# A change to a kernel

A Trainium2 kernel in Tile for eight cores. Each change is traced through the code before it is run; then its result is given, and at the end why.

## The inputs

From the reference program:

~~~python
kernel_name = 'mk_adaln_d1_jaxref_r8_06623f'
~~~

The reference program's inputs, by name, type and shape, before any split over the cores:

~~~text
L0_attn_x: bfloat16 [1, 1024, 256]
L0_attn_norm_w: bfloat16 [256]
L0_attn_wq: bfloat16 [2048, 256]
L0_attn_wk: bfloat16 [2048, 256]
L0_attn_wv: bfloat16 [2048, 256]
L0_attn_wo: bfloat16 [256, 2048]
L0_attn_qA: bfloat16 [16, 256]
L0_attn_qB: bfloat16 [2048, 16]
L0_attn_kA: bfloat16 [16, 256]
L0_attn_kB: bfloat16 [2048, 16]
L0_attn_vA: bfloat16 [16, 256]
L0_attn_vB: bfloat16 [2048, 16]
L0_attn_oA: bfloat16 [16, 2048]
L0_attn_oB: bfloat16 [256, 16]
L0_ffn_gate_w: bfloat16 [8, 256]
L0_ffn_w1: bfloat16 [8, 256, 176]
L0_ffn_w3: bfloat16 [8, 256, 176]
L0_ffn_w2: bfloat16 [8, 176, 256]
L0_ffn_sw1: bfloat16 [256, 352]
L0_ffn_sw3: bfloat16 [256, 352]
L0_ffn_sw2: bfloat16 [352, 256]
L0_c: bfloat16 [1, 256]
L0_wmod: bfloat16 [256, 1536]
~~~

## The kernel

This version passes the check below.

~~~python
import math
import ml_dtypes
import numpy as np
from concourse import bass, mybir
dt = mybir.dt
BF = dt.bfloat16
HF = dt.float16
F32 = dt.float32
ALU = mybir.AluOpType
AF = mybir.ActivationFunctionType
AX = mybir.AxisListType
ALL = ("core_a", "core_b", "hbm")
L = 1024
NT = 8
D = 256
NE, I, SI = 8, 176, 352
EI = NE * I
FI = EI + SI
NCH = 14
NWARM = 13
def input_shard_spec():
    return {
        "L0_attn_x": (None, ALL, None),
        "L0_attn_wq": (ALL, None),
        "L0_attn_wk": (ALL, None),
        "L0_attn_wv": (ALL, None),
        "L0_attn_wo": (None, ALL),
        "L0_attn_qB": (ALL, None),
        "L0_attn_kB": (ALL, None),
        "L0_attn_vB": (ALL, None),
        "L0_attn_oA": (None, ALL),
    }
def _tables():
    theta = (1.0 / 10000.0 ** (np.arange(64, dtype=np.float32) / 64)).astype(np.float32)
    ang = (np.arange(L, dtype=np.float32)[None, :] * theta[:, None]).astype(np.float32)
    rope = np.stack([np.cos(ang), np.sin(ang), -np.sin(ang)], 1)
    rope = np.concatenate([rope, rope], 0)
    p = (np.arange(128) % 64)[:, None]
    c = np.arange(128)[None, :]
    mask = np.where((c <= p + 64) & (c >= p + 1), 0.0, -1e30)
    mask0 = np.where(c >= 64, mask, -1e30)
    b = ml_dtypes.bfloat16
    small = np.concatenate([np.eye(128), mask, mask0], 1).astype(b)
    small = np.concatenate([small.view(np.uint16), np.eye(128).astype(np.float16).view(np.uint16)], 1).view(b)
    sel = np.repeat(np.eye(NE), I, axis=1)
    return rope.astype(np.float16), small, sel.astype(b)
def kernel(tc, ins, outs):
    nc = tc.nc
    out = outs[0]
    g = {k.replace("L0_", "").replace("attn_", "").replace("ffn_", ""): v for k, v in ins.items()}
    rope_np, small_np, sel_np = _tables()
    rope_d = nc.inline_tensor(rope_np, name="rope_tab")
    small_d = nc.inline_tensor(small_np, name="small_tab")
    sel_d = nc.inline_tensor(sel_np, name="sel_tab")
    groups = [list(range(8))]
    from contextlib import ExitStack
    with ExitStack() as st:
        cp = st.enter_context(tc.sbuf_pool(name="cp", bufs=1))
        wk2 = st.enter_context(tc.sbuf_pool(name="wk2", bufs=2))
        wk4 = st.enter_context(tc.sbuf_pool(name="wk4", bufs=5))
        pst = ExitStack()
        ps = pst.enter_context(tc.psum_pool(name="ps", bufs=1))
        def bank(nm):
            return ps.tile([128, 512], F32, name=nm)
        pairs = [ps.tile([128, 2, 512], F32, name=f"s{k}") for k in range(2)]
        def pair(k):
            return pairs[k]
        man = ExitStack()
        man.enter_context(tc.manual_schedule())
        xt = cp.tile([128, D], BF, name="xt")
        ct = cp.tile([128, 2], BF, name="ct")
        wmv = g["wmod"].rearrange("(p k) n -> p k n", k=2)
        wmA = cp.tile([128, 2, 512], BF, name="wmA")
        small = cp.tile([128, 512], BF, name="small")
        ident = small[:, 0:128]
        masks = small[:, 128:384]
        ident16 = small[:, 384:512].bitcast(HF)
        wqkv = cp.tile([128, 3, 2, 256], BF, name="wqkv")
        la = cp.tile([16, 4, 256], BF, name="la")
        lb = cp.tile([128, 8, 16], BF, name="lb")
        nw = cp.tile([128, 2], BF, name="nw")
        wo = cp.tile([128, 2, 256], BF, name="wo")
        wmG = cp.tile([128, 2, 2, 256], BF, name="wmG")
        wmB = cp.tile([128, 2, 512], BF, name="wmB")
        rope = cp.tile([128, 3, L], HF, name="rope")
        gw = cp.tile([8, 256], BF, name="gw")
        sel = cp.tile([128, EI], BF, name="sel")
        gates = cp.tile([128, 128], BF, name="gates")
        w1 = cp.tile([128, 2, FI], BF, name="w1")
        w3 = cp.tile([128, 2, FI], BF, name="w3")
        w2 = cp.tile([128, NCH, 256], BF, name="w2")
        v_al = cp.tile([128, NT, 256], HF, name="v_al")
        v_sh = cp.tile([128, NT, 256], HF, name="v_sh")
        kr = cp.tile([128, 2, 64 + L], HF, name="kr")
        mhalf = cp.tile([128, 1], F32, name="mhalf")
        warm = cp.tile([128, 256], BF, name="warm")
        scr = cp.tile([128, 2], F32, name="scr")
        def ld_w(eng, i, nm):
            eng.dma_start(out=wqkv[:, i], in_=g[nm].rearrange("(h p) i -> p h i", p=128))
        def ld_la(eng, i, nm):
            eng.dma_start(out=la[:, i, :], in_=g[nm][:, :])
        def ld_lb(eng, i, nm):
            eng.dma_start(out=lb[:, 2 * i : 2 * i + 2, :], in_=g[nm].rearrange("(h p) r -> p h r", p=128))
        nc.vector.memset(warm[:].bitcast(F32), 0.0)
        nc.vector.memset(sel[:].bitcast(F32), 0.0)
        nc.gpsimd.memset(mhalf[:], -0.5)
        nc.scalar.dma_start(out=ct[:], in_=g["c"][0].rearrange("(p k) -> p k", k=2))
        nc.sync.dma_start(out=xt[:], in_=g["x"][0])
        nc.sync.dma_start(out=wmA[:, :, 256:512], in_=wmv[:, :, 256:512])
        nc.sync.dma_start(out=wmA[:, :, 0:256], in_=wmv[:, :, 0:256])
        nc.scalar.activation(scr[:, 0:1], mhalf[:], AF.Tanh)
        nc.sync.dma_start(out=small[:], in_=small_d[:, :])
        ld_lb(nc.gpsimd, 0, "qB")
        ld_lb(nc.gpsimd, 1, "kB")
        ld_la(nc.gpsimd, 0, "qA")
        ld_w(nc.sync, 0, "wq")
        ld_w(nc.sync, 1, "wk")
        ld_w(nc.sync, 2, "wv")
        nc.sync.dma_start(out=wmG[:], in_=wmv.rearrange("p k (a n) -> p k a n", a=2)[:, :, :, 512:768])
        nc.sync.dma_start(out=wo[:], in_=g["wo"].rearrange("(o p) d -> p o d", p=128))
        ld_lb(nc.sync, 3, "oB")
        ld_la(nc.sync, 3, "oA")
        rope_v = rope_d[:, :, :]
        nc.sync.dma_start(out=rope[:, :, 0:512], in_=rope_v[:, :, 0:512])
        h2all = cp.tile([128, 8, 256], HF, name="h2all")
        ag = ExitStack()
        cc = ag.enter_context(tc.collective(replica_groups=groups, shared_outs=[h2all[:]], sems=1))
        nc.vector.memset(v_sh[0:64, 0, :].bitcast(F32), 0.0)
        nc.vector.memset(kr[:, :, 0:64].bitcast(F32), 0.0)
        nc.vector.memset(gates[:].bitcast(F32), 0.0)
        wps = bank("q1")
        wpx = [wps]
        def warm_pe(n):
            for _ in range(n):
                nc.tensor.matmul(wpx[0][:, 0:256], lhsT=warm[:, 0:128], rhs=warm[:, 0:256], start=True, stop=True)
        warm_pe(NWARM)
        def ln_stats(src, nm, between=None):
            bs = cp.tile([128, 6], F32, name="bs" + nm)
            nc.vector.bn_stats(bs[:], src)
            mv = cp.tile([128, 2], F32, name="mv" + nm)
            nc.vector.bn_aggr(mv[:], bs[:])
            rs = cp.tile([128, 1], F32, name="rs" + nm)
            if between:
                between()
            nc.vector.tensor_scalar(rs[:], mv[:, 1:2], 1e-5, None, ALU.add)
            nc.gpsimd.tensor_tensor(rs[:], rs[:], mhalf[:], ALU.pow)
            return mv, rs
        th = cp.tile([128, 2], F32, name="th")
        nc.scalar.activation(th[:], ct[:], AF.Tanh, scale=0.5)
        u32 = cp.tile([128, 2], F32, name="u32")
        mv1, rs1 = ln_stats(xt[:], "1", lambda: nc.vector.scalar_tensor_tensor(u32[:], th[:], 1.0, ct[:], ALU.add, ALU.mult))
        ld_la(nc.gpsimd, 1, "kA")
        nc.gpsimd.dma_start(out=nw[:], in_=g["norm_w"].rearrange("(c p) -> p c", p=128), allow_slow_non_contiguous=True)
        ld_lb(nc.gpsimd, 2, "vB")
        ld_la(nc.gpsimd, 2, "vA")
        u = cp.tile([128, 2, 2], BF, name="u")
        nc.vector.tensor_scalar(u[:, 0, :], u32[:], 0.5, None, ALU.mult)
        ub = cp.tile([128, 4, 128], BF, name="ub")
        nc.vector.tensor_copy(ub[:, 0:2], u[:, 0, :].unsqueeze(2).to_broadcast([128, 2, 128]))
        sx = [bank("x0"), bank("x1")]
        m_ca, m_sa = bank("q0")[:, 0:256], sx[1][:, 0:256]
        for m, off in ((m_ca, 256), (m_sa, 0)):
            for k in range(2):
                nc.tensor.matmul(m, lhsT=ub[:, k, :], rhs=wmA[:, k, off : off + 256], start=k == 0, stop=k == 1)
        xn1 = cp.tile([128, D], F32, name="xn1")
        nc.vector.tensor_scalar(xn1[:], xt[:], mv1[:, 0:1], rs1[:], ALU.subtract, ALU.mult)
        h1a = cp.tile([128, D], F32, name="h1a")
        nc.vector.scalar_tensor_tensor(h1a[:], m_ca, 1.0, xn1[:], ALU.add, ALU.mult)
        h1h = cp.tile([128, D], HF, name="h1h")
        nc.vector.tensor_tensor(h1h[:], h1a[:], m_sa, ALU.add)
        sq = cp.tile([128, D], F32, name="sq")
        ss = cp.tile([128, 1], F32, name="ss")
        nc.scalar.activation(sq[:], h1h[:], AF.Square, scale=1.0 / math.sqrt(D), accum_out=ss[:])
        sp0, sp1 = pair(0), pair(1)
        lbp = sx[0][0:16, :].bitcast(BF).rearrange("p (s d) -> p s d", s=8)
        lbt = cp.tile([16, 8, 128], HF, name="lbt")
        nws = cp.tile([128, 2, 2], F32, name="nws")
        wT = cp.tile([128, 2, 4, 128], HF, name="wT")
        wps2 = [t[:, 0, :].rearrange("p (m d) -> p m d", m=4) for t in (sp0, sp1)]
        def wslots():
            for i in (1, 0):
                for c in range(2):
                    wpv = wps2[c][:, 2 * i : 2 * i + 2, :].rearrange("p a (h d) -> p a h d", h=2)
                    for h in range(2):
                        yield i, c, h, wpv[:, :, h, :]
        for i, c, h, ov in wslots():
            nc.tensor.matmul(ov, lhsT=wqkv[:, i, h, 128 * c : 128 * c + 128], rhs=ident.rearrange("p (a d) -> p a d", a=2), start=i == 1 and h == 0, stop=False)
        for z in range(4):
            nc.tensor.transpose(lbp[:, z, :], lb[:, z, :], ident)
        nc.scalar.activation(lbt[:, 0:4], lbp[:, 0:4], AF.Copy, scale=1.0 / 16)
        wvp = sp0[:, 1, :].rearrange("p (c f) -> p c f", c=2)
        wop = sp1[:, 1, :].rearrange("p (h o f) -> p h o f", h=2, o=2)
        for c in range(2):
            for h in range(2):
                nc.tensor.matmul(wvp[:, c, 128 * h : 128 * h + 128], lhsT=wqkv[:, 2, h, 128 * c : 128 * c + 128], rhs=ident, start=c == 0 and h == 0, stop=False)
        mg_ps = [sx[1][:, 256:512], bank("q1")[:, 0:256]]
        def gain_mm(a, part):
            for q in (2 * part, 2 * part + 1):
                nc.tensor.matmul(mg_ps[a], lhsT=ub[:, q, :], rhs=wmG[:, q % 2, a, :], start=q == 0, stop=q == 3)
        gain_mm(0, 0)
        rr = cp.tile([128, 1], F32, name="rr")
        nc.vector.tensor_scalar(rr[:], ss[:], 1e-6, None, ALU.add)
        nc.gpsimd.tensor_tensor(rr[:], rr[:], mhalf[:], ALU.pow)
        diag = cp.tile([128, 128], HF, name="diag")
        nc.vector.tensor_scalar(diag[:], ident16, rr[:], None, ALU.mult)
        nc.vector.tensor_scalar(nws[:, :, 0], nw[:], 1.0 / math.sqrt(128.0), None, ALU.mult)
        nc.vector.tensor_copy(nws[:, :, 1], nw[:])
        h2p = [bank(f"q{c}")[:, 0:128] for c in range(2)]
        mine = cp.tile([128, 256], HF, name="mine")
        for c in range(2):
            nc.tensor.matmul(h2p[c], lhsT=h1h[:, 128 * c : 128 * c + 128], rhs=diag[:], start=True, stop=True)
        for i, c, h, ov in wslots():
            nc.tensor.matmul(ov, lhsT=la[:, i, 128 * c : 128 * c + 128], rhs=lbt[:, 2 * i + h, :].rearrange("p (a d) -> p a d", a=2), start=False, stop=i == 0 and h == 1)
        nc.vector.tensor_copy(mine[:, 0:128], h2p[0])
        nc.scalar.copy(mine[:, 128:256], h2p[1])
        (r1,) = cc.sems
        cc.remote_dma_broadcast_einops(h2all[:], mine[:], remote_sem=r1, repeat="R p f -> S p R f")
        cc.wait_inc(r1, 16, acquire=[h2all[:]])
        ag.close()
        nc.vector.scalar_tensor_tensor(u[:, 1, :], u32[:], 0.5, u[:, 0, :], ALU.mult, ALU.subtract)
        ag_i = nc.vector.tensor_copy(ub[:, 2:4], u[:, 1, :].unsqueeze(2).to_broadcast([128, 2, 128]))
        for z in range(4, 8):
            nc.tensor.transpose(lbp[:, z, :], lb[:, z, :], ident)
        nc.scalar.activation(wT[:, 0, 2:4, :], wps2[0][:, 2:4, :], AF.Copy, scale=nws[:, 0, 1:2])
        nc.vector.tensor_scalar(wT[:, 1, 2:4, :], wps2[1][:, 2:4, :], nws[:, 1, 1:2], None, ALU.mult)
        nc.scalar.activation(wT[:, 0, 0:2, :], wps2[0][:, 0:2, :], AF.Copy, scale=nws[:, 0, 0:1])
        nc.scalar.activation(lbt[:, 4:8], lbp[:, 4:8], AF.Copy, scale=1.0 / 16)
        nc.vector.tensor_scalar(wT[:, 1, 0:2, :], wps2[1][:, 0:2, :], nws[:, 1, 0:1], None, ALU.mult)
        mg = cp.tile([128, 256], F32, name="mg")
        gt = cp.tile([128, 2, 256], F32, name="gt")
        ga2 = cp.tile([128, 2, 256], F32, name="ga2")
        m_g0, m_g1 = mg_ps
        gain_mm(0, 1)
        gain_mm(1, 0)
        gain_mm(1, 1)
        for h in range(2):
            for o in range(2):
                nc.tensor.matmul(wop[:, h, o, :], lhsT=wo[:, o, 128 * h : 128 * h + 128], rhs=ident, start=h == 0 and o == 0, stop=False)
        h1 = cp.tile([128, D], F32, name="h1")
        nc.vector.tensor_scalar(gt[:, 0], m_g0, 0.0, 0.5, ALU.is_ge, ALU.subtract)
        nc.vector.tensor_tensor(h1[:], h1a[:], m_sa, ALU.add)
        nc.scalar.activation(mg[:], m_g1, AF.Copy, scale=4.0)
        ga = ga2[:, 0]
        nc.vector.scalar_tensor_tensor(ga, m_g0, 4.0, gt[:, 0], ALU.mult, ALU.mult)
        nc.vector.scalar_tensor_tensor(ga, ga, 0.5, gt[:, 0], ALU.max, ALU.mult)
        wvT = cp.tile([128, 2, 256], HF, name="wvT")
        woT = cp.tile([128, 2, 256], HF, name="woT")
        for c in range(2):
            for h in range(2):
                nc.tensor.matmul(wvp[:, c, 128 * h : 128 * h + 128], lhsT=la[:, 2, 128 * c : 128 * c + 128], rhs=lbt[:, 4 + h, :], start=False, stop=c == 1 and h == 1)
        for h in range(2):
            for o in range(2):
                nc.tensor.matmul(wop[:, h, o, :], lhsT=la[:, 3, 128 * h : 128 * h + 128], rhs=lbt[:, 6 + o, :], start=False, stop=h == 1 and o == 1)
        for c in range(2):
            nc.scalar.activation(wvT[:, c, :], wvp[:, c, :], AF.Copy, scale=nws[:, c, 1:2])
        def wo_fold(h):
            nc.vector.tensor_tensor(woT[:, h, :], wop[:, h].rearrange("p o f -> p (o f)"), ga, ALU.mult)
        part = cp.tile([128, NT, 256], HF, name="part")
        T = 256
        warm16 = warm[:].bitcast(HF)
        G = {}
        J = {}
        PC = {"0": (0, 256), "1": (256, 256), "2": (512, 256), "3": (768, 256)}
        def qk_mm(pc, i, bk):
            t0, n = PC[pc]
            r0, nr = t0 // 128, n // 128
            qk = bk[:, 0 : 2 * n].rearrange("p (m t) -> p m t", m=2)
            for m in range(2):
                for c in range(2):
                    nc.tensor.matmul(
                        qk[:, m, :].rearrange("p (r t) -> p r t", t=128),
                        lhsT=wT[:, c, 2 * i + m, :], rhs=h2all[:, r0 : r0 + nr, 128 * c : 128 * c + 128],
                        start=c == 0, stop=c == 1)
            G["p", pc, i] = qk
        def qk_out(pc, i, cpy):
            n = PC[pc][1]
            b = G[pc, i] = wk4.tile([128, 2, n], HF, name=f"qkb{i}{n}")
            cpy(b[:], G["p", pc, i])
        def rope_cos(pc, i, eng):
            t0, n = PC[pc]
            t1 = G["c", pc, i] = wk4.tile([128, 2, n], HF, name=f"t1{i}{n}")
            eng.tensor_tensor(t1[:], G[pc, i][:], rope[:, 0, t0 : t0 + n].unsqueeze(1).to_broadcast([128, 2, n]), ALU.mult)
        def rope_sin(pc, i, eng):
            t0, n = PC[pc]
            t2 = G["s", pc, i] = wk4.tile([128, 2, n], HF, name=f"t2{i}{n}")
            eng.tensor_tensor(t2[:], G[pc, i][:], rope[:, 1:3, t0 : t0 + n], ALU.mult)
        def rope_add(pc, a, eng):
            t0, n = PC[pc]
            eng.tensor_tensor(kr[:, a, 64 + t0 : 64 + t0 + n], G["c", pc, 1][:, a, :], G["s", pc, 1][:, 1 - a, :], ALU.add)
        def v_mm(j0, dst):
            for k in range(2):
                for c in range(2):
                    nc.tensor.matmul(dst[:, 256 * k : 256 * k + 256], lhsT=h2all[:, j0 + k, 128 * c : 128 * c + 128], rhs=wvT[:, c, :], start=c == 0, stop=c == 1)
        def v_out(j0, n, src, eng):
            eng(v_al[:, j0 : j0 + n, :].rearrange("p j f -> p (j f)"), src)
        def v_shift(j0):
            n = 2 if j0 < 6 else 1
            nc.sync.dma_start(out=v_sh[64:128, j0 : j0 + 2, :], in_=v_al[0:64, j0 : j0 + 2, :])
            nc.sync.dma_start(out=v_sh[0:64, j0 + 1 : j0 + 1 + n, :], in_=v_al[64:128, j0 : j0 + n, :])
        def scores(j, s):
            pc, (t0, _) = next((p, v) for p, v in PC.items() if v[0] <= 128 * j < v[0] + v[1])
            t1, t2, to = G["c", pc, 0], G["s", pc, 0], 128 * j - t0
            J[j] = dict(s=s)
            for ph in range(5):
                for sb in range(2):
                    for h in range(2):
                        hs = slice(64 * h, 64 * h + 64)
                        o = s[64 * sb : 64 * sb + 64, h, 0:128]
                        if ph == 0:
                            mk = 128 if (j == 0 and sb == 0) else 0
                            nc.tensor.matmul(o, lhsT=ident[hs, 64 * h : 64 * h + 64], rhs=masks[hs, mk : mk + 128], start=True, stop=False)
                            continue
                        trig, a = divmod(ph - 1, 2)
                        kc = 128 * j + 64 * sb
                        nc.tensor.matmul(
                            o, lhsT=(t1, t2)[trig][hs, a, to + 64 * sb : to + 64 * sb + 64],
                            rhs=kr[hs, a if trig == 0 else 1 - a, kc : kc + 128], start=False, stop=ph == 4)
        def row_max(j):
            J[j]["nm"] = nm = wk4.tile([128, 2], F32, name="nm")
            nc.vector.tensor_reduce(nm[:], J[j]["s"][:, :, 0:128], AX.X, ALU.max, negate=True)
        def exps(j):
            d = J[j]
            d["pb"] = wk4.tile([128, 2, 128], HF, name="pb")
            d["ls"] = wk4.tile([128, 2], F32, name="ls")
            for h in range(2):
                nc.scalar.activation(d["pb"][:, h, :], d["s"][:, h, 0:128], AF.Exp, bias=d["nm"][:, h : h + 1], accum_out=d["ls"][:, h : h + 1])
        def recip(j):
            J[j]["rl"] = wk4.tile([128, 2], F32, name="rl")
            nc.vector.reciprocal(J[j]["rl"][:], J[j]["ls"][:])
        def norm(j, eng):
            d = J[j]
            if eng is nc.gpsimd:
                eng.tensor_tensor(d["pb"][:], d["pb"][:], d["rl"][:].unsqueeze(2).to_broadcast([128, 2, 128]), ALU.mult)
                return
            for h in range(2):
                nc.vector.tensor_scalar(d["pb"][:, h, :], d["pb"][:, h, :], d["rl"][:, h : h + 1], None, ALU.mult)
        def transp(j, bk):
            d = J[j]
            d["pT"] = bk[:, 0:128].bitcast(HF).rearrange("p (h q) -> p h q", h=2)
            for h in range(2):
                nc.tensor.transpose(d["pT"][:, h, :], d["pb"][:, h, :], ident16)
        def transp_out(j, cpy):
            d = J[j]
            d["pTs"] = wk4.tile([128, 2, 128], HF, name="pTs")
            cpy(d["pTs"][:], d["pT"])
        def pv(j, bk):
            d = J[j]
            d["oT"] = oT = bk[:, 0:256].rearrange("p (h q) -> p h q", h=2)
            for h in range(2):
                for sb in range(2):
                    nc.tensor.matmul(oT[:, h, 64 * sb : 64 * sb + 64], lhsT=(v_sh, v_al)[sb][:, j, 128 * h : 128 * h + 128],
                                     rhs=d["pTs"][:, h, 64 * sb : 64 * sb + 64], start=True, stop=True)
        def pv_out(j, cpy):
            d = J[j]
            d["oTs"] = wk4.tile([128, 2, 128], HF, name="oTs")
            cpy(d["oTs"][:], d["oT"])
        def wo_mm(j, bk):
            d = J[j]
            d["o"] = bk[:, 0:256]
            for h in range(2):
                nc.tensor.matmul(d["o"], lhsT=d["oTs"][:, h, :], rhs=woT[:, h, :], start=h == 0, stop=h == 1)
        def wo_out(j, cpy):
            J["last"] = cpy(part[:, j, :], J[j]["o"])
        rl_i = nc.sync.dma_start(out=rope[:, :, 512:L], in_=rope_v[:, :, 512:L])
        tc.add_manual_dep(rl_i.ins, ag_i.ins.name, mybir.DependencyInfo(mybir.DependencyClass.Sync, mybir.DependencyReason.DATA), reason="behind the all-gather")
        nc.sync.dma_start(out=wmB[:], in_=wmv[:, :, 768:1280])
        nc.sync.dma_start(out=gw[:], in_=g["gate_w"][:, :])
        nc.sync.dma_start(out=sel[0:8, :], in_=sel_d[:, :])
        late = []
        for wt, sh in ((w1, "sw1"), (w3, "sw3")):
            late.append((wt[:, :, EI:FI], g[sh].rearrange("(p c) i -> p c i", c=2)))
        late.append((w2[:, 11:13, :], g["sw2"][0:256, :].rearrange("(k p) o -> p k o", p=128)))
        late.append((w2[0:96, 13, :], g["sw2"][256:352, :]))
        w2v = g["w2"].rearrange("e i o -> (e i) o").rearrange("(k p) o -> p k o", p=128)
        late.append((w2[:, 0:6, :], w2v[:, 0:6]))
        late.append((w2[:, 6:11, :], w2v[:, 6:11]))
        for e0 in (0, 4):
            for wt, ex in ((w1, "w1"), (w3, "w3")):
                for c in range(2):
                    late.append((
                        wt[:, c, e0 * I : (e0 + 4) * I].rearrange("p (e i) -> p e i", e=4),
                        g[ex].rearrange("e (p c) i -> p c e i", c=2)[:, c, e0 : e0 + 4],
                    ))
        tail = [late.pop() for _ in range(2)][::-1]
        def load(n):
            for _ in range(n):
                if late:
                    o, i = late.pop(0)
                    nc.sync.dma_start(out=o, in_=i)
        sbc = cp.tile([128, 4], F32, name="sbc")
        gwT = cp.tile([128, 2, 8], F32, name="gwT")
        gbh = cp.tile([128, 256], HF, name="gbh")
        w2g = cp.tile([128, NCH, 256], HF, name="w2g")
        xg = cp.tile([128, D], F32, name="xg")
        xgs = cp.tile([128, 2, D], HF, name="xgs")
        id32 = cp.tile([128, 128], F32, name="id32")
        def fold_gb(eng, a, b, rows=128):
            eng.tensor_tensor(w2g[0:rows, a:b, :], w2[0:rows, a:b, :], gbh[0:rows].unsqueeze(1).to_broadcast([rows, b - a, 256]), ALU.mult)
        ga_t, gb_t = gt[:, 1], ga2[:, 1]
        gain_fold = [
            lambda: nc.gpsimd.tensor_scalar(ga_t, mg[:], 0.0, 0.5, ALU.is_ge, ALU.subtract),
            lambda: nc.gpsimd.tensor_tensor(gb_t, ga_t, mg[:], ALU.mult),
        ]
        def m_bias(bk):
            J["mb"] = bk
            for i, off in enumerate((0, 256)):
                wmb = wmB[:, :, off : off + 256].rearrange("p k (m c) -> p k c m", c=2)
                for c in range(2):
                    for q in range(4):
                        nc.tensor.matmul(
                            bk[:, 2 * i + c : 2 * i + c + 1], lhsT=wmb[:, q % 2, c, :], rhs=u[:, q // 2, q % 2 : q % 2 + 1],
                            start=q == 0, stop=q == 3)
        def bias_out():
            nc.vector.tensor_copy(sbc[:, 0:2], J["mb"][:, 0:2])
            nc.vector.tensor_scalar(sbc[:, 2:4], J["mb"][:, 2:4], 1.0, None, ALU.add)
        def gate_w(bk):
            J["gw"] = bk[:, 0:16].rearrange("p (c e) -> p c e", c=2)
            gwv = gw[:].rearrange("e (m c) -> e c m", c=2)
            for c in range(2):
                nc.tensor.matmul(J["gw"][:, c, :], lhsT=gwv[:, c, :], rhs=small[0:8, 0:8], start=True, stop=True)
        def gate_out():
            nc.vector.tensor_copy(gwT[:], J["gw"])
        plan = """
            gf_0 Kmm_0>q1 woT0 Kmm_2>x0 gf_1 Kev_0 woT1 Qmm_0>q0 Kev_2 Kcos_0 Qmm_2>x1 Ksin_0 Qev_0 Kcos_2 Vmm_0>q1
            Qev_2 kr0_0 Ksin_2@g kr1_0 Kmm_1>x0 Qsin_0 Vev_0 Qcos_0 Qmm_1>q0 vsh_0 Kev_1 Qsin_2 Qcos_2@g sc_0>s0 kr0_2
            Qev_1 Ksin_1 Qmm_3>x1 nm_0 Kcos_1 kr1_2@g Vmm_2>q1 ex_0 Qcos_1 sc_1>s1 kr1_1@g Qsin_1 Qev_3 rl_0 sc_5>s0 kr0_1
            nm_1 no_0@g Vev_2 Kmm_3>x0 nm_5 ex_1 vsh_2 Qcos_3@g Qsin_3 tr_0>q0 Vmm_1>x1 Kev_3@v ex_5 sc_2>s1 rl_1 Kcos_3
            Ksin_3@g Vev_1 sc_4>s0 nm_2 Vmm_3>q1 vsh_1 pT_0 ex_2 rl_5 nm_4 no_1@g pv_0>x0 kr0_3 kr1_3 ex_4 sc_3>s1 rl_2
            oT_0@v no_2@g tr_1>x1 nm_3 Vev_3 sc_7>s0 rl_4 no_5@g pT_1 ex_3 vsh_3 tr_2>q0 no_4 pv_1>x0 tr_4>q1 nm_7
            tr_5>x1 oT_1 pT_2 sc_6>s1 ex_7 rl_3 pT_4 pv_2>x0 pT_5 no_3@g nm_6 pv_4>q0 pv_5>q1 oT_2 wo_0>x1 rl_7 oT_4@v
            ex_6 no_7@g tr_3>x0 oT_5@v wo_2>q0 pT_3 wo_1>q1 pa_0 rl_6 tr_7>x0 pa_2 no_6 wo_4>x1 pa_1 tr_6>q0 pT_7
            pa_4 pv_3>q1 pT_6 pv_7>x0 wo_5>x1 oT_3 oT_7@v pv_6>q0 wo_3>q1 pa_5@v oT_6 wo_7>x0 pa_3 wo_6>x1
            pa_7@v pa_6
        """
        banks = {"s0": pairs[0], "s1": pairs[1]}
        for nm in ("x0", "x1", "q0", "q1"):
            banks[nm] = bank(nm)
        stages = {
            "sc": scores, "nm": row_max, "ex": exps, "rl": recip, "no": norm, "tr": transp, "pT": transp_out, "pv": pv,
            "oT": pv_out, "wo": wo_mm, "pa": wo_out,
        }
        sides = {
            "woT0": lambda: wo_fold(0), "woT1": lambda: wo_fold(1),
        }
        load(8)
        n_sh = 0
        for item in plan.split():
            item, _, bk = item.partition(">")
            item, _, e = item.partition("@")
            eng = nc.gpsimd if e == "g" else nc.vector
            args = [banks[bk]] if bk else []
            if item in sides:
                sides[item](*args)
                continue
            op, ix = item.split("_")
            cpy = {"": nc.vector.tensor_copy if op == "pT" else nc.scalar.copy, "v": nc.vector.tensor_copy, "a": nc.scalar.copy}.get(e)
            if op in ("pT", "oT", "pa"):
                args = [cpy]
            if op == "no":
                args = [eng]
            if op == "gf":
                gain_fold[int(ix)]()
            elif op in stages:
                stages[op](int(ix), *args)
            elif op == "Vmm":
                v_mm(2 * int(ix), *args)
                J["v", ix] = args[0]
            elif op == "Vev":
                v_out(2 * int(ix), 2, J["v", ix][:], cpy)
                v_shift(2 * int(ix))
                n_sh += 1
                load((1, 0, 1, 99)[n_sh - 1])
            elif op == "vsh":
                pass
            elif op[:2] == "kr":
                rope_add(ix, int(op[2]), eng)
            else:
                {"mm": qk_mm, "ev": qk_out, "cos": rope_cos, "sin": rope_sin}[op[1:]](
                    ix, int(op[0] == "K"), *(args if op[1:] == "mm" else [cpy] if op[1:] == "ev" else [eng]))
        for o, i in tail:
            tl_i = nc.sync.dma_start(out=o, in_=i)
            tc.add_manual_dep(tl_i.ins, J["last"].ins.name, mybir.DependencyInfo(mybir.DependencyClass.Sync, mybir.DependencyReason.DATA), reason="behind the exchange")
        recv = cp.tile([128, 8, 256], HF, name="recv")
        with tc.collective(replica_groups=groups, shared_outs=[recv[:]], sems=1) as cc:
            (r1,) = cc.sems
            cc.remote_dma_broadcast_einops(recv[:], part[:], remote_sem=r1, rearrange="R p S f -> S p R f")
            cc.wait_inc(r1, 16, acquire=[recv[:]])
        pst.close()
        pm = st.enter_context(tc.psum_pool(name="pm", bufs=1))
        def pb1(k):
            return pm.tile([128, 512], F32, name=f"b{k}")
        nc.scalar.activation(scr[:, 1:2], part[:, 7, 255:256], AF.Silu)
        m_bias(pb1(2))
        gate_w(pb1(3))
        nc.gpsimd.tensor_tensor(xg[:], h1[:], ga, ALU.mult)
        nc.gpsimd.tensor_tensor(xg[:], xg[:], xt[:], ALU.add)
        nc.gpsimd.tensor_copy(id32[:], ident)
        nc.vector.scalar_tensor_tensor(gbh[:], gb_t, 0.5, ga_t, ALU.max, ALU.mult)
        fold_gb(nc.gpsimd, 11, 13)
        fold_gb(nc.gpsimd, 13, 14, 96)
        bias_out()
        gate_out()
        fold_gb(nc.vector, 0, 6)
        nc.vector.tensor_copy(xgs[:, 0], xg[:])
        nc.vector.tensor_tensor(xgs[:, 1], xg[:], xgs[:, 0], ALU.subtract)
        fold_gb(nc.vector, 6, 11)
        wpx[0] = pb1(7)
        warm_pe(10)
        so = [pb1(k)[:, 0:128] for k in range(2)]
        bs2 = cp.tile([128, 2, 6], F32, name="bs2")
        for k in range(2):
            ks = slice(128 * k, 128 * k + 128)
            for q in range(2):
                nc.tensor.matmul(so[k], lhsT=ident16, rhs=xgs[:, q, ks], start=q == 0, stop=False)
        for k in range(2):
            ks = slice(128 * k, 128 * k + 128)
            for r in range(8):
                nc.tensor.matmul(so[k], lhsT=ident16, rhs=recv[:, r, ks], start=False, stop=r == 7)
            nc.vector.bn_stats(bs2[:, k, :], so[k])
        mv2 = cp.tile([128, 2], F32, name="mv2")
        nc.vector.bn_aggr(mv2[:], bs2[:])
        rs2 = cp.tile([128, 1], F32, name="rs2")
        nc.vector.tensor_scalar(rs2[:], mv2[:, 1:2], 1e-5, None, ALU.add)
        nc.gpsimd.tensor_tensor(rs2[:], rs2[:], mhalf[:], ALU.pow)
        x1 = cp.tile([128, D], F32, name="x1")
        xc = cp.tile([128, D], F32, name="xc")
        for k in range(2):
            ks = slice(128 * k, 128 * k + 128)
            nc.scalar.copy(x1[:, ks], so[k])
            nc.vector.tensor_scalar(xc[:, ks], so[k], mv2[:, 0:1], None, ALU.subtract)
        xn = cp.tile([128, 2, 128], F32, name="xn")
        xcv = xc[:].rearrange("p (m c) -> p c m", c=2)
        nc.vector.tensor_scalar(xn[:, 0, :], xcv[:, 0, :], rs2[:], None, ALU.mult)
        nc.scalar.activation(xn[:, 1, :], xcv[:, 1, :], AF.Copy, scale=rs2[:])
        warm_pe(4)
        y = [pb1(5)[:, 0:128], pb1(6)[:, 0:128]]
        for k in range(2):
            nc.tensor.matmul(y[k], lhsT=id32[:], rhs=x1[:, 128 * k : 128 * k + 128], start=True, stop=False)
        warm_pe(1)
        hT32 = cp.tile([128, 2, 128], F32, name="hT32")
        hTb = cp.tile([128, 2, 128], BF, name="hTb")
        hid = cp.tile([128, NCH, 128], BF, name="hid")
        wbs = cp.tile([128, 11, 128], BF, name="wbs")
        gT = cp.tile([128, 128], BF, name="gT")
        v8 = cp.tile([128, 8], F32, name="v8")
        dv = cp.tile([128, 1], F32, name="dv")
        tg = cp.tile([128, 1], F32, name="tg")
        q1 = cp.tile([128, 8], F32, name="q1")
        m2 = cp.tile([128, 8], F32, name="m2")
        g1 = cp.tile([128, 8], F32, name="g1")
        order = [[11, 12, 13], [0, 1, 2, 3], [4, 5, 6, 7], [8, 9], [10]]
        M = {}
        def cw(ch):
            return min(128, FI - 128 * ch)
        def segs(chs):
            n = len(chs)
            return [(0, n, 128)] if chs[-1] != 13 else [(0, n - 1, 128), (n - 1, n, 96)]
        def xT(c, b):
            M["xT", c] = b[:, 0:128]
            nc.tensor.transpose(M["xT", c], xn[:, c, :], id32[:])
        def mod_t(dst, c, act):
            if act:
                nc.scalar.activation(dst[:, c, :], M["xT", c], AF.Identity, bias=sbc[:, c : c + 1], scale=sbc[:, 2 + c : 3 + c])
            else:
                nc.vector.tensor_scalar(dst[:, c, :], M["xT", c], sbc[:, 2 + c : 3 + c], sbc[:, c : c + 1], ALU.mult, ALU.add)
        def up(i, b, w, key):
            dst = M[key, i] = b[:].rearrange("p (k t) -> p k t", k=4)
            for k, ch in enumerate(order[i]):
                for c in range(2):
                    nc.tensor.matmul(dst[0 : cw(ch), k, :], lhsT=w[:, c, 128 * ch : 128 * ch + cw(ch)], rhs=hTb[:, c, :], start=c == 0, stop=c == 1)
        def silu(i):
            sh = M["sh", i] = wk4.tile([128, 4, 128], BF, name="sh")
            for a, b, pn in segs(order[i]):
                nc.scalar.activation(sh[0:pn, a:b, :], M["hp", i][0:pn, a:b, :], AF.Silu)
        def glu(i):
            n = len(order[i])
            hg = M["hg", i] = wk4.tile([128, 4, 128], BF, name="hg")
            nc.vector.tensor_tensor(hg[:, 0:n, :], M["sh", i][:, 0:n, :], M["gp", i][:, 0:n, :], ALU.mult)
        def weighted(i, eng):
            chs = order[i]
            if chs[0] >= 11:
                for a, b, pn in segs(chs):
                    nc.vector.tensor_tensor(hid[0:pn, chs[0] + a : chs[0] + b, :], M["sh", i][0:pn, a:b, :], M["gp", i][0:pn, a:b, :], ALU.mult)
                return
            n = len(chs)
            eng.tensor_tensor(hid[:, chs[0] : chs[0] + n, :], M["hg", i][:, 0:n, :], wbs[:, chs[0] : chs[0] + n, :], ALU.mult)
        def bcast(i, b):
            wb = M["bc", i] = b[:].rearrange("p (k t) -> p k t", k=4)
            for k, ch in enumerate(order[i]):
                nc.tensor.matmul(wb[:, k, :], lhsT=sel[:, 128 * ch : 128 * ch + 128], rhs=gT[:], start=True, stop=True)
        def bcast_out(i, cpy):
            n, c0 = len(order[i]), order[i][0]
            cpy(wbs[:, c0 : c0 + n, :], M["bc", i][:, 0:n, :])
        def down(i, last):
            for ch in order[i]:
                for k in range(2):
                    nc.tensor.matmul(y[k], lhsT=hid[0 : cw(ch), ch, :], rhs=w2g[0 : cw(ch), ch, 128 * k : 128 * k + 128], start=False, stop=last and ch == order[i][-1])
        def logits(b):
            M["lg"] = b[:, 0:8]
            for c in range(2):
                nc.tensor.matmul(M["lg"], lhsT=hT32[:, c, :], rhs=gwT[:, c, :], start=c == 0, stop=c == 1)
        def gates_t(b):
            M["gT"] = b[:, 0:64].bitcast(BF)
            nc.tensor.transpose(M["gT"], gates[:], ident)
        small_ops = {
            "lg": logits, "gT": gates_t,
            "v8": lambda: nc.vector.max(v8[:], M["lg"]),
            "dv": lambda: nc.vector.tensor_tensor(dv[:], v8[:, 0:1], v8[:, 1:2], ALU.subtract),
            "tg": lambda: nc.scalar.activation(tg[:], dv[:], AF.Tanh, scale=0.5),
            "q1": lambda: nc.vector.tensor_scalar(q1[:], M["lg"], v8[:, 0:1], -0.5, ALU.is_ge, ALU.add),
            "m2": lambda: nc.vector.tensor_scalar(m2[:], M["lg"], v8[:, 1:2], None, ALU.is_ge),
            "g1": lambda: nc.vector.tensor_scalar(g1[:], q1[:], tg[:], 0.5, ALU.mult, ALU.add),
            "ga": lambda: nc.vector.tensor_tensor(gates[:, 0:8], g1[:], m2[:], ALU.mult),
            "gTc": lambda: nc.vector.tensor_copy(gT[:], M["gT"]),
        }
        plan = """
            xT0>0 xT1>1 hb0@a hb1@v hf0@v hf1@a gp2>2 lg>3 hp1>4 v8 dv m2 hp2>7 tg q1 sh1 g1 hp0>0 ga sh2 gT>1 gp1>3
            gTc sh0 hg2 bc1>4 hp3>7 hg1 wb1@a hp4>1 bc2>0 gp4>2 sh3 gp3>4 hd1 wb2@a bc3>3 gp0>7 hg3 wb3@a dn1 hd2 sh4
            hd3@g hd0 bc4>0 dn2 wb4@a hg4 dn0 hd4@g dn3 dn4
        """
        mb = {k: pb1(int(k)) for k in "012347"}
        n_dn = 0
        for item in plan.split():
            item, _, bk = item.partition(">")
            item, _, e = item.partition("@")
            args = [mb[bk]] if bk else []
            cpy = nc.vector.tensor_copy if e == "v" else nc.scalar.copy
            if item in small_ops:
                small_ops[item](*args)
                continue
            op, i = item[:-1], int(item[-1])
            if op == "xT":
                xT(i, *args)
            elif op in ("hb", "hf"):
                mod_t(hTb if op == "hb" else hT32, i, e == "a")
            elif op in ("hp", "gp"):
                up(i, args[0], w1 if op == "hp" else w3, op)
            elif op == "sh":
                silu(i)
            elif op == "hg":
                glu(i)
            elif op == "hd":
                weighted(i, nc.gpsimd if e == "g" else nc.vector)
            elif op == "bc":
                bcast(i, *args)
            elif op == "wb":
                bcast_out(i, cpy)
            else:
                n_dn += 1
                down(i, n_dn == len(order))
        ob = cp.tile([128, D], BF, name="ob")
        nc.vector.tensor_copy(ob[:, 0:128], y[0])
        nc.scalar.copy(ob[:, 128:256], y[1])
        oall = cp.tile([128, 8, 256], BF, name="oall")
        ov = out[0].rearrange("(r p) f -> p r f", p=128)
        with tc.collective(replica_groups=groups, shared_outs=[oall[:]], sems=4) as cc:
            pieces = [slice(p, p + 32) for p in range(0, 128, 32)]
            for r1, hs in zip(cc.sems, pieces):
                cc.remote_dma_broadcast_einops(oall[hs], ob[hs], remote_sem=r1, repeat="R p f -> S p R f")
            for r1, hs in zip(cc.sems, pieces):
                cc.wait_inc(r1, 16, acquire=[oall[hs]])
                nc.sync.dma_start(out=ov[hs], in_=oall[hs])
        man.close()
~~~

## The check

Each version is built for the chip and then run in the instruction-level simulator with its race detector on. The run must end, and the outputs must be finite and agree with the reference within bounds. A version can fail by a data race, a semaphore race, a deadlock, NaN or inf, wrong values, a read of memory that it has not written, or a refusal by the build. The simulator fills memory that was never written with NaN and refuses most reads of bytes that still belong to an earlier tile. Tile gives a tile its slot at its first write; tiles of one tag take their slots in the order in which the code first writes them, while other ready work may be reordered; a deadlock over slots is found when the kernel is built. The race detector takes semaphore waits and drains, with what follows from them, as order. Queue order serves between TensorE's matmuls and transposes, except in the row-tile case below; on another engine it does not order a compute instruction's write after an earlier compute instruction's read, whatever the distance. It also counts as data races, when nothing orders them, two engines on one PSUM bank and 32-partition quadrant, reads included; two matmuls from different row tiles of one tiling mode into one bank and quadrant; and two Pool instructions in which different Q7 cores both read or both write the same 16 partitions, the cores being counted from each operand's start partition. A wait on an engine's compute instruction covers its earlier compute instructions. Most reads of SBUF or PSUM bytes last written under another tensor's name are refused, padding included.

## Change 1, to the kernel above

~~~diff
--- before.py
+++ after.py
@@ -480,6 +480,8 @@
         for o, i in tail:
             tl_i = nc.sync.dma_start(out=o, in_=i)
             tc.add_manual_dep(tl_i.ins, J["last"].ins.name, mybir.DependencyInfo(mybir.DependencyClass.Sync, mybir.DependencyReason.DATA), reason="behind the exchange")
+        nc.gpsimd.tensor_tensor(xg[:], h1[:], ga, ALU.mult)
+        nc.gpsimd.tensor_tensor(xg[:], xg[:], xt[:], ALU.add)
         recv = cp.tile([128, 8, 256], HF, name="recv")
         with tc.collective(replica_groups=groups, shared_outs=[recv[:]], sems=1) as cc:
             (r1,) = cc.sems
@@ -492,8 +494,8 @@
         nc.scalar.activation(scr[:, 1:2], part[:, 7, 255:256], AF.Silu)
         m_bias(pb1(2))
         gate_w(pb1(3))
-        nc.gpsimd.tensor_tensor(xg[:], h1[:], ga, ALU.mult)
-        nc.gpsimd.tensor_tensor(xg[:], xg[:], xt[:], ALU.add)
+        nc.vector.tensor_copy(xgs[:, 0], xg[:])
+        nc.vector.tensor_tensor(xgs[:, 1], xg[:], xgs[:, 0], ALU.subtract)
         nc.gpsimd.tensor_copy(id32[:], ident)
         nc.vector.scalar_tensor_tensor(gbh[:], gb_t, 0.5, ga_t, ALU.max, ALU.mult)
         fold_gb(nc.gpsimd, 11, 13)
@@ -501,8 +503,6 @@
         bias_out()
         gate_out()
         fold_gb(nc.vector, 0, 6)
-        nc.vector.tensor_copy(xgs[:, 0], xg[:])
-        nc.vector.tensor_tensor(xgs[:, 1], xg[:], xgs[:, 0], ALU.subtract)
         fold_gb(nc.vector, 6, 11)
         wpx[0] = pb1(7)
         warm_pe(10)
@@ -520,8 +520,7 @@
         mv2 = cp.tile([128, 2], F32, name="mv2")
         nc.vector.bn_aggr(mv2[:], bs2[:])
         rs2 = cp.tile([128, 1], F32, name="rs2")
-        nc.vector.tensor_scalar(rs2[:], mv2[:, 1:2], 1e-5, None, ALU.add)
-        nc.gpsimd.tensor_tensor(rs2[:], rs2[:], mhalf[:], ALU.pow)
+        nc.gpsimd.tensor_scalar(rs2[:], mv2[:, 1:2], 1e-5, -0.5, ALU.add, ALU.pow)
         x1 = cp.tile([128, D], F32, name="x1")
         xc = cp.tile([128, D], F32, name="xc")
         for k in range(2):
~~~

### Trace

1. The hunks in order.
   - Hunk 1 puts two Pool instructions before the second collective: `xg = h1 * ga`, then `xg = xg + xt`. They touch SBUF tiles `xg`, `h1`, `ga2[:, 0]`, `xt`.
   - Hunk 2 removes those two from after the collective and puts the Vector split of `xg` into `xgs[:, 0]` and `xgs[:, 1]` there.
   - Hunk 3 removes the split from between the two Vector folds.
   - Hunk 4 replaces a Vector add and a Pool `pow` with one Pool `tensor_scalar(rs2[:], mv2[:, 1:2], 1e-5, -0.5, ALU.add, ALU.pow)`. It touches `mv2` and `rs2`.
   - No tag, bank, shape or semaphore count changes.

2. Hunk 1, sources. `h1` is written by `nc.vector.tensor_tensor(h1[:], h1a[:], m_sa, ALU.add)`, long before the plan. `ga` is finished by `scalar_tensor_tensor(ga, ga, 0.5, gt[:, 0], ALU.max, ALU.mult)`, also before it. `xt` comes from the second DMA. `xg` is declared with `id32`, before the plan, in `cp` with its own name, so no slot is shared. All are SBUF, which Pool can read; PSUM is not touched. Every source is written before its read, under its own name.

3. Does the second Pool instruction race with the first? It reads `xg` at partitions 0-127, which the first wrote at 0-127. Core k owns 16k to 16k+15 in both, so no core reads another core's partitions. The in-place form stood in the old code as a tile dependency, and Tile tracks it as read-after-write and write-after-write. Closed by the semaphore wait that Tile generates for this tracked dependency; `xg[:]` having the same start partition in both lines only keeps different Q7 cores off the same 16 partitions of it.

4. Does Pool work placed before the collective stall or deadlock it? The schedule is manual, so Pool's order is code order: the last `@g` plan item is `no_7@g`, then the two adds, then the broadcast. The adds wait only on Vector work from before the plan and on the `xt` DMA. None of these waits on the exchange. `part` is written by `wo_out` on Scalar or Vector, independently of `xg`. No cycle forms; the cost is some delay on the send if Pool issues it. The issuing engine of the broadcast is not printed, but either case leaves no backward wait.

5. Could the collective's scope forbid accesses? The adds stand before `with tc.collective(...)`, and their tiles are not in `shared_outs=[recv[:]]`. `recv` is first touched after them. Closed.

6. Hunk 2: the split now follows `gate_w` and precedes `gbh`. `xgs[:, 0]` is HF, from an F32 `xg`; the second line reads `xgs[:, 0]` just written by the same engine. The Trainium skill's page on VectorE warns that such a back-to-back read can be stale without a semaphore. Does Tile emit one? Both lines name the tile `xgs`, and Tile tracks read-after-write and generates the semaphores; the two instructions were adjacent before too, with the same dependency. Two SBUF inputs both start in quadrant 0, so the held/hang model is not met.

7. Does the move upset a neighbour? `gbh` reads `gb_t` and `ga_t`, from Pool `gf_0` and `gf_1` early in the plan. `fold_gb(nc.gpsimd, 11, 13)` needs `gbh`, which now waits behind two Vector ops, and these need `xg` from Pool ops that come earlier on Pool than the folds. Pool: adds, `id32` copy, folds. Vector: split, `gbh`, `bias_out`. Vector waits for the adds, Pool's folds wait for `gbh`: no cycle. The matmuls reading `xgs[:, q, ks]` come afterwards, so every write still precedes its reader.

8. Hunk 4: is the operand set legal? Pool reads `mv2[:, 1:2]`, SBUF F32 [128, 1], and writes `rs2` of the same shape. The immediates 1e-5 and -0.5 are fp32. Is a two-operation `tensor_scalar` accepted on Pool? `nc.gpsimd.tensor_scalar(ga_t, mg[:], 0.0, 0.5, ALU.is_ge, ALU.subtract)` is that form with two immediates. `ALU.pow` on Pool appears as a `tensor_tensor` op: `nc.gpsimd.tensor_tensor(rs2[:], rs2[:], mhalf[:], ALU.pow)`. Pool `tensor_scalar` with `pow` is not shown in the code, and the Trainium skill does not say whether it is accepted. This stays a residual risk of refusal.

9. Values: (var + 1e-5) to the power -0.5 equals the previous chain, since `mhalf` holds -0.5. The order `add` then `pow` puts the first scalar with the first op, as `is_ge` 0.0 then `subtract` 0.5 shows. Base is positive, so no NaN. Vector's remaining ops read `mv2[:, 0:1]`: reads against a Pool read, no write.

10. Readers of `rs2`: the Vector `tensor_scalar` on `xn[:, 0, :]` and the Scalar `activation` with `scale=rs2[:]` wait on the Pool writer through the tile. `mv2` reaches Pool from `bn_aggr` by a cross-engine wait. `mhalf` keeps its other readers.

11. Forecast: a pass is expected. The riskiest new access is Pool's `pow` in `tensor_scalar`; its form is matched by `gf_0` and its operation by the earlier `pow` lines, with refusal as the one remaining doubt. The moved accesses close on tracked tiles and acyclic waits.

Verdict before the run: it passes the check (chance of passing: 86 in 100).

### Result

The version was refused by the build.

~~~text
AssertionError: tensor_scalar on nc.gpsimd: op0=add and op1=pow must each be one of bypass, add, subtract, mult, max, min, is_equal, is_gt, is_ge, is_le, is_lt, the Pool engine's TENSOR_SCALAR op set (neuron-cc: NCC_IXCG966 "Instruction engine check failed (Pool)"; a bit-vector op pair is a Vector-engine-only form there, NCC_IBIR766). not_equal and the bit-vector ops run on nc.vector.tensor_scalar; divide, pow, mod and abs_max on neither engine's tensor_scalar
~~~

## Trying a fix

Step 8 left exactly this refusal open. The message's `op0=add` and `op1=pow` are the new `rs2` line's; `add` is in Pool's TENSOR_SCALAR set, `pow` in neither engine's. The `pow` has to return to `tensor_tensor` with `mhalf`, while the add may stay on Pool. `gf_0`'s operations are both listed.

~~~diff
--- before.py
+++ after.py
@@ -521,5 +521,6 @@
         nc.vector.bn_aggr(mv2[:], bs2[:])
         rs2 = cp.tile([128, 1], F32, name="rs2")
-        nc.gpsimd.tensor_scalar(rs2[:], mv2[:, 1:2], 1e-5, -0.5, ALU.add, ALU.pow)
+        nc.gpsimd.tensor_scalar(rs2[:], mv2[:, 1:2], 1e-5, None, ALU.add)
+        nc.gpsimd.tensor_tensor(rs2[:], rs2[:], mhalf[:], ALU.pow)
         x1 = cp.tile([128, D], F32, name="x1")
         xc = cp.tile([128, D], F32, name="xc")
~~~

The add is in the printed Pool set, and the `pow` regains the `tensor_tensor` form that `rr` and `rs1` use. Both stay on Pool, as the change intended. The in-place read of `rs2` has the same start partition as its writer and is tracked through the tile. The new form is a Pool `tensor_scalar` with one operation; a refusal of it, or a fault in the moved `xg` lines hidden until now, is unlikely. Chance of passing: 91 in 100.

The patched version passed the check.

The run confirms that a one-operation Pool `tensor_scalar` followed by the `tensor_tensor` power builds, and that the moved `xg` and `xgs` lines pass with it; the patched version was not run on a chip. The patch cures the fault. It gives up the fusion into one instruction but keeps the add on Pool and adds no order beyond what the data need.

## Why change 1 failed

The rule comes from the message: each op of a `tensor_scalar` must be in the op set of that instruction on its engine. Before the change the add was a Vector `tensor_scalar` and the power a Pool `tensor_tensor` with `mhalf` as exponent, a form that the rule does not restrict. Moving the fused line to `nc.vector` would not have helped.

On a chip. The build refuses this version, so no program exists and nothing reaches a chip.

The trace in hindsight. Step 8 saw the risk and weighed it too lightly, and step 11 kept it as the one remaining doubt but still forecast a pass because "its form is matched by `gf_0` and its operation by the earlier `pow` lines". That assumed that a form legal with one op pair and an op legal in another form make a legal combination.

The printed code pointed the other way. All three original `pow` uses, for `rs`, `rr` and `rs2`, go through `nc.gpsimd.tensor_tensor` with the tile `mhalf` as exponent, each after a separate Vector add of an epsilon. An author able to fuse add and `pow` would hardly need that exponent operand. This is strong evidence, not proof; the op list itself is the builder's.

The refusal came at build time, so the run of the failing version tested none of the accesses in steps 2 to 7. The patched version keeps those moves and passed, which agrees with the closings there, the absence of a cycle in steps 4 and 7 included.

To carry over. When a change writes a `tensor_scalar` with new ops or on another engine, fused or not, check each op against that instruction's own op set on that engine: `pow` accepted in Pool's `tensor_tensor` says nothing of `pow` in its `tensor_scalar`.
